# A change to a kernel

A Trainium2 kernel in raw Bass for eight cores. Each change is traced through the code before it is run; then its result is given, and at the end why.

## The inputs

From the reference program:

~~~python
kernel_name = 'mk_xattn_ffn_d4_seqx_r8_05b3f1'
~~~

The reference program's inputs, by name, type and shape, before any split over the cores:

~~~text
x: float32 [4, 256, 256]
ctx_2048: float32 [4, 256, 256]
itok_BxS_0_1023: int32 [4, 256]
itok_BxS_13_99985: int32 [4, 256]
mask_BxS2_bk0: bool [4, 256]
L0_ffn_w1: float32 [704, 256]
L0_ffn_w2: float32 [256, 704]
L0_ffn_w3: float32 [704, 256]
L1_ffn_router_w: float32 [8, 256]
L1_ffn_w1: float32 [8, 352, 256]
L1_ffn_w2: float32 [8, 256, 176]
L2_xattn_W_kvc: float32 [256, 64]
L2_xattn_W_dq: float32 [256, 96]
L2_xattn_W_uq: float32 [96, 2048]
L2_xattn_W_qr: float32 [96, 1024]
L2_xattn_W_uk: float32 [64, 2048]
L2_xattn_W_kr: float32 [64, 64]
L2_xattn_W_uv: float32 [64, 2048]
L2_xattn_W_o: float32 [2048, 256]
L2_ffn_gate_weight: float32 [32, 256]
L2_ffn_gate_up_proj: float32 [32, 192, 256]
L2_ffn_down_proj: float32 [32, 256, 96]
L3_ffn_Wq: float32 [256, 256]
L3_ffn_Wk: float32 [256, 256]
L3_ffn_Wv: float32 [256, 256]
L3_ffn_Wo: float32 [256, 256]
L3_ffn_w_ln1: float32 [256]
L3_ffn_w_ln2: float32 [256]
L3_ffn_Wr: float32 [8, 256]
L3_ffn_Wg: float32 [8, 512, 256]
L3_ffn_Wu: float32 [8, 512, 256]
L3_ffn_Wd: float32 [8, 256, 512]
~~~

## The kernel

This version passes the check below. Parts that the changes do not touch are left out, as marked.

~~~python
from contextlib import ExitStack
import numpy as np
import concourse.bass as bass
from concourse import mybir
F32 = mybir.dt.float32
BF16 = mybir.dt.bfloat16
F32R = mybir.dt.float32r
I32 = mybir.dt.int32
U8 = mybir.dt.uint8
ALU = mybir.AluOpType
ACT = mybir.ActivationFunctionType
AX = mybir.AxisListType
NCORES = 8
P = 128
B, S, D = 4, 256, 256
T = S
NT = T // P
# ... lines 18 to 35 left out
QUADS = NT * H2 // 4
QUADS3 = H3 // 4
MOES = {"moe1": dict(E=8, F=176, same=False), "moe2": dict(E=32, F=96, same=False), "moe3": dict(E=4, F=256, same=True)}
first = 0
for m in MOES.values():
    m["N"] = m["E"] * m["F"] // P
    m["first"] = first
    first += m["N"]
REST1 = MOES["moe1"]["F"] - P
ORDER1 = [e * (P + REST1) + f for some in (range(P), range(P, P + REST1)) for e in range(MOES["moe1"]["E"]) for f in some]
PIECES = 3
CHUNKS = first
RAW = 8
GATE_SLOTS = 3
DOWN_SLOTS = 10
GU_BANKS = 4
KEPT = 12
CB_BANKS = (4, 5, 6)
Y_FROM = 5
SHARE_FROM = 4
LEAD = {"moe1": 4, "moe2": 6, "moe3": 3}
LOADED_FIRST = RAW + 6
# ... lines 58 to 64 stand in the diff
XN_ALL = {n: i + (1 if n == "moe4" else NT) for n, i in XN_TILES.items()}
TURNED = {n: i for i, n in enumerate(n for n in NORMED if n not in ("fp8", "ffn0"))}
MOVED = {n: i for i, n in enumerate(n for n in TURNED if n != "moe3")}
MIXED = {n: i for i, n in enumerate((*MOES, "moe4"))}
WEIGHED = {n: i for i, n in enumerate(("moe3", "moe1", "moe2", "moe4"))}
CWT_BANK = {"moe3": 3, "moe1": 6, "moe2": 6}
PAIRED = {"moe1": 0}
PAIRED["moe2"] = PAIRED["moe1"] + -(-MOES["moe1"]["N"] // 2)
PAIRED["moe3"] = PAIRED["moe2"] + -(-MOES["moe2"]["N"] // 2)
SAVED = {n: i for i, n in enumerate(("attn1", "moe1", "attn2", "moe2", "moe3", "ln3"))}
IDLE = {"context": (6, 8), "ffn0": (6, 18), "turn0": (7, 6), "attn1": (1, 5), "moe1": (1, 6), "attn2": (3, 11), "moe2": (3, 11), "moe3": (3, 11), "attn3": (3, 17),
        "moe4": (3, 9)}
ROUTED = {n: i for i, n in enumerate(("moe1", "moe2", "moe4"))}
FILLS = {0: (("own", 4, 4), ("own", 5, 5)), 1: (("rope", 2, 7),), 2: (("own", 6, 7),), 3: (("own", 7, 7),), 4: (("rope", 3, 7),)}
FIRST_FILLS = (("own", 0, 4), ("rope", 0, 7), ("own", 1, 5), ("own", 2, 2), ("own", 3, 3), ("rope", 1, 6))
ALL_FILLS = FIRST_FILLS + tuple(f for i in sorted(FILLS) for f in FILLS[i])
ACT_FILLS = (("own", 2, 2), ("own", 3, 3))
DVE_FILLS = tuple(f for f in ALL_FILLS if f not in ACT_FILLS)
def fills_read(f):
    return DVE_FILLS.index(f) + 1
def chunk_moe(n):
    for name, m in MOES.items():
# ... lines 87 to 94 left out
        self.eng, self.sem, self.n = eng, sem, 0
# ... lines 96 to 100 left out
def build(nc, a, out):
    ctx = ExitStack()
    with ctx:
# ... lines 104 to 106 left out
        def sem(name):
            if name not in sems:
                sems[name] = ctx.enter_context(nc.semaphore(name))
            return sems[name]
        def arena(name, size, whole_dt=F32):
            whole = sb(name, [P, size // 4], whole_dt)
            end = [0]
            def piece(shape, dt=whole_dt, at=None):
                n = int(np.prod(shape[1:])) * mybir.dt.size(dt) // 4
                end[0] = end[0] if at is None else at // 4
                v = whole[0:shape[0], end[0]:end[0] + n]
                end[0] += n
                assert end[0] * 4 <= size, (name, end[0] * 4)
                v = v if dt == whole_dt else v.bitcast(dt)
                dims = [f"d{j}" for j in range(len(shape) - 1)]
                return v if len(dims) == 1 else v.rearrange(
                    f"p ({' '.join(dims)}) -> p {' '.join(dims)}", **dict(zip(dims, shape[1:])))
            return piece
        ps = ctx.enter_context(nc.psum_tensor("ps", [P, 8, 512], F32))
# ... lines 126 to 132 left out
        xnT = sb("xnT", [P, KD, T])
        x_hi, x_lo = (sb(n, [P, KD, T], F32R) for n in ("x_hi", "x_lo"))
# ... lines 135 to 140 left out
        rounding = sb("rounding", [P, 2])
        ones16 = sb("ones16", [1, P], BF16)
        zero16 = sb("zero16", [P, 512], BF16)
        ctxT = sb("ctxT", [P, KD, S])
        ctxTf = ctxT[:, :, :].rearrange("p k s -> p (k s)")
        ctx_sb = sb("ctx_sb", [P, KD, D])
        big = arena("big", 64 * 1024)
        w1T, w3T = (big([P, KD * F0]) for _ in range(2))
        w2T = big([FC0, NC0 * D])
        w1q, w3q = (big([P, KD, F0], BF16) for _ in range(2))
        w2q = big([FC0, NC0, D], BF16)
        WuqT, WukT, WuvT = big([P, H2, QC]), big([P, H2, KVC]), big([P, H2, KVC])
        Wo2 = big([P, H2, D])
        Wqr = big([QC, H2, R2])
        qs = [[big([P, 2, S], at=0 if j == 0 and p == 0 else None) for p in range(2)] for j in range(4)]
        E = [big([P, 4, S]) for _ in range(4)]
        ET = [big([P, 8, P]) for _ in range(2)]
        oT = [big([P, 8, P]) for _ in range(NT)]
        Wq3, Wk3 = (big([P, KD, H3 * HP3]) for _ in range(2))
        Wv3 = big([P, KD, D])
        Wo3 = big([P, QUADS3, D])
# ... lines 162 to 168 stand in the diff
        absolute = rounded([P, NC0 * D], at=0)
        q_hi, q_lo = rounded([P, 4, 2, S], at=0), rounded([P, 4, 2, S])
        small = arena("small", 16 * 1024)
        xq, xqT = small([P, NT, D], BF16), small([P, KD, T], BF16)
        ctxq = small([P, KD, S], BF16)
        ctxqf = ctxq.rearrange("p k s -> p (k s)")
        sg0, h0_first = small([P, 2, F0H]), small([P, 2, F0H])
        hq = [small([P, F0], BF16) for _ in range(NT)]
# ... lines 177 to 183 stand in the diff
        raw = sb("raw", [P, RAW, 3 * D])
        UNIT = KD * 512 + 2 * D
        units = [big([P, UNIT], at=4 * 1024), big([P, UNIT]), big([P, UNIT], at=40 * 1024)]
        early = len(units)
        units += [raw[:, 2 * j:2 * j + 2, :].rearrange("p r n -> p (r n)") for j in range(RAW // 2)]
        before_attn3 = len(units)
# ... lines 190 to 195 stand in the diff
        cwT, cwT3 = sb("cwT", [P, T], BF16), sb("cwT3", [P, T], BF16)
        amc, amx = (sb(n, [P, NT * KD]) for n in ("amc", "amx"))
        ds, qs8 = (sb(n, [P, 2, NT * KD]) for n in ("ds", "qs8"))
        dsx, dsw, qsx, qsw = ds[:, 0, :], ds[:, 1, :], qs8[:, 0, :], qs8[:, 1, :]
        amc_top, amc_diag = sb("amc_top", [4, 1]), sb("amc_diag", [4, 4])
        sxw = sb("sxw", [P, NT, KD, 2])
        wsum, wmean, wscale = (sb(n, [P, 3]) for n in ("wsum", "wmean", "wscale"))
        amr, deq, qsc, gsc, usc = (sb(n, [P, NT]) for n in ("amr", "deq", "qsc", "gsc", "usc"))
        amh, qsh, dqh = (sb(n, [P, NT]) for n in ("amh", "qsh", "dqh"))
        mask_words = sb("mask_words", [P, S // 4], I32)
        mask_all = mask_words[:, :].bitcast(U8)
        maskneg = sb("maskneg", [1, S], BF16)
        valid = sb("valid", [P, 1])
        mx1, es1, rs1 = (sb(n, [P, NT]) for n in ("mx1", "es1", "rs1"))
        logit, left = (sb(n, [P, NT, 48]) for n in ("logit", "left"))
        top, pick = (sb(n, [P, NT, 8]) for n in ("top", "pick"))
        rt = sb("rt", [P, NT])
        prob_ps, rest_ps = (ps[:, 7, at:at + 64].rearrange("p (t e) -> p t e", t=NT) for at in (64, 128))
        renorm_ps, sums_ps, out_ps = (ps[:, 7, at:at + NT * 8].rearrange("p (t e) -> p t e", t=NT) for at in (192, 224, 256))
        going_on = sb("going_on", [P, NT * 8])
        inv_ps = ps[:, 7, 288:288 + NT]
        prob, cw = sb("prob", [P, NT, 32]), sb("cw", [P, NT, 32])
# ... lines 218 to 222 left out
        absorbed = arena("absorbed", 12 * 1024)
        Aq, Aqr = absorbed([QC, H2, P]), absorbed([QC, H2, R2])
        owners2 = absorbed([P, 32, MOES["moe2"]["F"]], BF16, at=0)
# ... lines 226 to 263 left out
        def turned_cw(name):
            return bank16(CWT_BANK[name])[:, 2 * T:3 * T]
        def weighed(name, c):
            return ps[:, CB_BANKS[c // 2 % 3], c % 2 * T:(c % 2 + 1) * T]
# ... lines 268 to 273 left out
        def unit_parts(u):
            w = units[u % len(units)]
            return (w[:, 0:KD * 512].rearrange("p (k f) -> p k f", k=KD),
                    w[:, KD * 512:UNIT].rearrange("p (j d) -> p j d", j=2))
        block = ctx.enter_context(nc.Block())
        @block.sync
        def _(sp):
            def load(dst, name, sm):
                sp.dma_start(dst, a[name]).then_inc(sem(sm), 16)
# ... lines 283 to 289 left out
            sp.dma_start(mask_words[:, :], a["mask"].partition_broadcast(P).rearrange("p o t -> p (o t)")
# ... lines 291 to 305 left out
            def load_chunk(n):
                name, c = chunk_moe(n)
                if n >= RAW:
                    sp.wait_ge(sem("down_split"), n - RAW + 1)
                sp.dma_start(raw[:, n % RAW, 0:chunk_width(n)], a[f"{name}_w"][c]).then_inc(sem(f"raw{n % RAW}_loaded"), 16)
            for n in range(LOADED_FIRST):
                load_chunk(n)
            sp.wait_ge(sem("Aq_ready"), 2)
            sp.wait_ge(sem("Bo_ready"), 4)
            sp.wait_ge(sem("Aqr_ready"), 1)
            for dst, n in ((Wq3, "Wq3"), (Wk3, "Wk3"), (Wv3, "Wv3"), (Wo3, "Wo3")):
                load(dst, n, "attn3_loaded")
            for dst, n in ((wln1, "wln1"), (wln2, "wln2")):
                sp.dma_start(dst, a[n].partition_broadcast(P).rearrange("p o t -> p (o t)")).then_inc(sem("attn3_loaded"), 16)
            for n in range(LOADED_FIRST, CHUNKS):
                load_chunk(n)
            for u in range(UNITS):
                if u == 0:
                    sp.wait_ge(sem("attn2_y_ready"), QUADS)
                elif u == early:
                    sp.wait_ge(sem("down_split"), CHUNKS)
                elif u == before_attn3:
# ... lines 328 to 334 stand in the diff
        @block.gpsimd
        def _(pool):
            G = nc.gpsimd
            def inverse_root(name, to=rstd, n=NT):
                pool.wait_ge(sem("var_ready"), NORM[name] + 1)
                G.tensor_tensor(to[:, 0:n], rtmp[:, 0:n], neghalf[:, 0:n], ALU.pow).then_inc(sem("rstd_ready"), 1)
            def low_gate(n):
                width = gate_width(n)
                pool.wait_ge(sem("gate_hi_made"), n + 1)
                G.tensor_tensor(gate_lo[n % GATE_SLOTS][:, 0:width], raw[:, n % RAW, 0:width],
                                gate_hi[n % GATE_SLOTS][:, 0:width].bitcast(F32), ALU.subtract).then_inc(sem("gate_split"), 1)
            def low_down(n):
                pool.wait_ge(sem("down_hi_made"), n + 1)
                G.tensor_tensor(down_lo[n % DOWN_SLOTS], raw[:, n % RAW, gate_width(n):chunk_width(n)],
                                down_hi[n % DOWN_SLOTS].bitcast(F32), ALU.subtract).then_inc(sem("down_split"), 1)
            def first_low(n):
                for k in range(n, n + GATE_SLOTS):
                    low_gate(k)
                low_down(n)
            def low_parts(name, stop):
                m = MOES[name]
                for n in range(m["first"], m["first"] + m["N"]):
# ... lines 357 to 360 left out
            G.memset(neghalf[:, :], -0.5).then_inc(sem("filled"), 1)
            G.memset(wsum[:, :], 0.0).then_inc(sem("filled"), 1)
            G.memset(cw_parts[:, :, :], 0.0).then_inc(sem("filled"), 1)
            G.memset(mv[:, :, 2:3], LN_EPS).then_inc(sem("filled"), 1)
            G.memset(ones[:, :], 1.0).then_inc(sem("filled"), 1)
            G.memset(ones16[:, :], 1.0).then_inc(sem("filled"), 1)
            G.memset(zero16[:, :], 0.0).then_inc(sem("filled"), 1)
            G.memset(rounding[:, 0:1], ROUND)
            G.memset(rounding[:, 1:2], -ROUND).then_inc(sem("filled"), 1)
# ... lines 370 to 377 left out
            G.tensor_tensor(KT[:, :], KT[:, :], KT_sin, ALU.add).then_inc(sem("KT_ready"), 1)
            pool.wait_ge(sem("KT_hi_ready"), 1)
            G.tensor_tensor(KT_lo[:, :], KT[:, :], KT_hi[:, :].bitcast(F32), ALU.subtract).then_inc(sem("KT_split"), 1)
            inverse_root("attn2")
            for n, (_, j, _) in enumerate(ACT_FILLS):
                pool.wait_ge(sem("q_own_saved"), n + 1)
                q1 = qs[j][0][KVC:P, :, :]
                G.tensor_tensor(q1, q1, qcos[KVC:P, :].unsqueeze(1).to_broadcast([P - KVC, 2, S]), ALU.mult
                                ).then_inc(sem("q_own_turned"), 1)
            pool.wait_ge(sem("q_own_turned"), len(ACT_FILLS))
            for g in range(1, PAIRS // 2):
                pool.wait_ge(sem("q_fill_read"), fills_read(next(f for f in ALL_FILLS if f[:2] == ("rope", g))))
                for hp in (2 * g, 2 * g + 1):
                    q1, q2 = (q[KVC:P, :, :] for q in qs[hp % 4])
                    G.tensor_tensor(q1, q1, q2, ALU.add).then_inc(sem("q2_ready"), 1)
                pool.wait_ge(sem("q2_ready"), 2 * g + 2)
                for hp in (2 * g, 2 * g + 1):
                    pool.wait_ge(sem("q2_hi_ready"), hp + 1)
                    G.tensor_tensor(q_lo[:, hp % 4, :, :], qs[hp % 4][0], q_hi[:, hp % 4, :, :].bitcast(F32), ALU.subtract
                                    ).then_inc(sem("q2_split"), 1)
                pool.wait_ge(sem("q2_split"), 2 * g + 2)
            first_low(MOES["moe2"]["first"])
            inverse_root("moe2")
            low_parts("moe2", CHUNKS)
            inverse_root("moe3")
# ... lines 403 to 416 stand in the diff
            def high_gate(n):
                width = gate_width(n)
                act.wait_ge(sem(f"raw{n % RAW}_loaded"), 16 * (n // RAW + 1))
                if n >= GATE_SLOTS:
                    act.wait_ge(sem("gu_ready"), n - GATE_SLOTS + 1)
                A.copy(gate_hi[n % GATE_SLOTS][:, 0:width], raw[:, n % RAW, 0:width]).then_inc(sem("gate_hi_made"), 1)
            def high_down(n):
                if n >= DOWN_SLOTS:
                    act.wait_ge(sem("down_done"), n - DOWN_SLOTS + 1)
                A.copy(down_hi[n % DOWN_SLOTS], raw[:, n % RAW, gate_width(n):chunk_width(n)]).then_inc(sem("down_hi_made"), 1)
            def first_high(n):
                for k in range(n, n + GATE_SLOTS):
                    high_gate(k)
                high_down(n)
            def move_xnT(name, tiles=NT):
                act.wait_ge(sem("xn_turned"), KD * TURNED[name] + KD)
                A.copy(xnT[:, 1, 0:tiles * P], ps[:, 5, 0:tiles * P]).then_inc(sem("xnT_act"), 1)
            def save_x(name, tiles=NT):
                act.wait_ge(sem("xn_ready"), XN_ALL["attn3" if name == "ln3" else name])
                for t in range(tiles):
                    ins = A.copy(x[:, t, :], residual(name, t))
                ins.then_inc(sem("x_saved"), 1)
            def split_xT(name, tiles=NT):
                act.wait_ge(sem("xn_turned"), KD * TURNED[name] + KD)
                A.copy(x_hi[:, 1, 0:tiles * P], ps[:, 5, 0:tiles * P]).then_inc(sem("x_hi_act"), 1)
            def turn_back_cw(name):
                act.wait_ge(sem("cw_turned"), WEIGHED[name] + 1)
                A.copy(weights_row(name)[:, :], turned_cw(name)).then_inc(sem("cwT_made"), 1)
# ... lines 445 to 492 left out
            def move_Bo(q):
                act.wait_ge(sem("Bo_ready"), q + 1)
                A.copy(Bo[:, 2 * q:2 * q + 2, :].rearrange("p j d -> p (j d)"), ps[:, 2 + q % 2, :]).then_inc(sem("Bo_moved"), 1)
            for t in range(NT):
                act.wait_ge(sem("hq_turned"), 2 * t + 1)
                A.copy(hqT[t][:, 0:NC0 // 2, :].rearrange("p c t -> p (c t)"), bank16(4 * (1 - t))[0:FC0, 0:NC0 // 2 * P]
                       ).then_inc(sem("hqT_act"), 1)
            for t in range(NT):
                act.wait_ge(sem("Aq_ready"), t + 1)
                some = slice(t * H2 // 2, (t + 1) * H2 // 2)
                A.copy(Aq[:, some, 0:KVC], ps[0:QC, 6 + t, :].rearrange("p (h c) -> p h c", c=KVC)).then_inc(sem("Aq_moved"), 1)
# ... lines 504 to 508 left out
            A.copy(kvT[:, :], ps[0:KVC, 7, 0:S]).then_inc(sem("kvT_moved"), 1)
# ... lines 510 to 513 left out
            for t in range(NT):
                act.wait_ge(sem("e1_turned"), t + 1)
                A.copy(ET1[:, t, :], ps[:, t, S:2 * S]).then_inc(sem("et1_ready"), 1)
# ... lines 517 to 519 left out
            A.copy(kvc[:, :, :].rearrange("p t c -> p (t c)"), ps[:, 7, S:S + KD * KVC]).then_inc(sem("kvc_moved"), 1)
# ... lines 521 to 525 left out
            def moe_silu(name, stop=CHUNKS):
                m = MOES[name]
                side = 0 if m["same"] else 1
                for c in range(m["N"]):
# ... lines 530 to 532 left out
                    act.wait_ge(sem("gu_ready"), n + 1)
                    if c >= KEPT:
                        act.wait_ge(sem("h_made"), PAIRED[name] + (c - KEPT) // 2 + 1)
                    A.activation(kept_sg[:, c % KEPT, :], ps[:, bank, 0:T], ACT.Silu)
                    A.copy(kept_u[:, c % KEPT, :], ps[:, bank, side * T:(side + 1) * T]).then_inc(sem("sg_ready"), 1)
# ... lines 538 to 547 left out
            A.copy(KT_hi[:, :], KT[:, :]).then_inc(sem("KT_hi_ready"), 1)
# ... lines 549 to 551 left out
            A.copy(qcT[:, :], ps[0:QC, 7, 0:S]).then_inc(sem("latent_moved"), 1)
            def query_hi(g):
                for hp in (2 * g, 2 * g + 1):
# ... lines 555 to 557 left out
                    A.copy(q_hi[:, hp % 4, :, :], qs[hp % 4][0]).then_inc(sem("q2_hi_ready"), 1)
            def move_turned2(p):
                act.wait_ge(sem("attn_e_turned"), p + 1)
                if p >= 2:
                    act.wait_ge(sem("attn_o_done"), p - 1)
                half = slice(1, 2) if p >= SHARE_FROM else slice(0, 2)
                A.copy(ET[p % 2][:, 4 * half.start:8, :].rearrange("p j t -> p (j t)"),
                       ps[:, 4 + half.start:6, :].rearrange("p a n -> p (a n)")).then_inc(sem("attn_et_act"), 1)
            def query_hi_one(hp):
                act.wait_ge(sem("q2_ready"), hp + 1)
                A.copy(q_hi[:, hp, :, :], qs[hp][0]).then_inc(sem("q2_hi_ready"), 1)
            act.wait_ge(sem("down_done"), MOES["moe2"]["first"])
            query_hi_one(0)
            for f in ACT_FILLS:
                act.wait_ge(sem("q_filled"), ALL_FILLS.index(f) + 1)
                A.copy(qs[f[1]][0].rearrange("p h s -> p (h s)"), ps[:, f[2], :]).then_inc(sem("q_own_saved"), 1)
            query_hi_one(1)
            for i in range(QUADS + 3):
# ... lines 576 to 586 left out
                p = i - 3
                if 0 <= p < QUADS:
                    g, tt = p // 2, p % 2
                    act.wait_ge(sem("attn_o_done"), p + 1)
                    A.copy(oT[tt][:, 2 * g:2 * g + 2, :].rearrange("p j t -> p (j t)"), ps[:, 6, tt * T:(tt + 1) * T]
                           ).then_inc(sem("attn2_oT_ready"), 1)
                if i in (0, 2, 4):
                    query_hi(i // 2 + 1)
                if QUADS <= i + 1 < QUADS + GATE_SLOTS:
                    if i + 1 == QUADS:
                        act.wait_ge(sem("attn_s_ready"), QUADS)
                    high_gate(MOES["moe2"]["first"] + i + 1 - QUADS)
            m2 = MOES["moe2"]
            high_down(m2["first"])
            act.wait_ge(sem("q_filled"), len(ALL_FILLS))
            A.copy(owners2, owner[:, :].unsqueeze(2).to_broadcast([P, 32, MOES["moe2"]["F"]])).then_inc(sem("owners2_made"), 1)
            save_x("moe2")
            move_xnT("moe2")
            split_xT("moe2")
            route_exp("moe2", 32)
            moe_silu("moe2")
# ... lines 608 to 621 stand in the diff
            def move_keys(i):
                act.wait_ge(sem("attn3_q_moved"), i + 1)
                if i >= 2:
                    act.wait_ge(sem("attn_s_ready"), QUADS + i - 1)
                A.copy(k3[i % 2], ps[:, 6 + i % 2, P:P + S]).then_inc(sem("attn3_k_moved"), 1)
            def move_o3(p):
                act.wait_ge(sem("attn_o_done"), QUADS + p + 1)
                if p >= 2:
# ... lines 630 to 638 stand in the diff
                    hh = 4 * i + h
                    score = head_scores(i, h)
                    ins = A.activation(score, score, ACT.Exp, bias=nmx[:, i % 2, h:h + 1], scale=-1.0,
                                       accum_out=es3[:, hh:hh + 1])
                ins.then_inc(sem("attn_e_ready"), 1)
            def move_turned3(p):
                act.wait_ge(sem("attn_e_turned"), QUADS + p + 1)
                if p >= 2:
                    act.wait_ge(sem("attn_o_done"), QUADS + p - 1)
                A.copy(ET[p % 2][:, 4:8, :].rearrange("p j t -> p (j t)"), ps[:, 5, :]).then_inc(sem("attn_et_act"), 1)
            exp3(0)
# ... lines 650 to 655 stand in the diff
                if p + 1 == QUADS3 - 1:
                    exp3(p + 1)
                move_turned3(p)
                if 2 <= p + 1 < QUADS3 - 1:
                    exp3(p + 1)
            move_o3(QUADS3 - 2)
            move_o3(QUADS3 - 1)
            act.wait_ge(sem("xn_ready"), XN_ALL["moe4"])
            A.copy(xl[:, 0, :], ps[:, 7, 0:D]).then_inc(sem("xl_saved"), 1)
            move_xnT("moe4", 1)
            split_xT("moe4", 1)
            route_exp("moe4", E4, 1)
            for u in range(UNITS + 1):
                if u < UNITS:
                    act.wait_ge(sem("gu_ready"), CHUNKS + u + 1)
                    if u >= 2:
                        act.wait_ge(sem("h4_made"), u - 1)
                    A.activation(sg4[u % 2], ps[:, u % SLOT_BANKS4, 0:D], ACT.Silu).then_inc(sem("sg4_ready"), 1)
                if u >= 1:
# ... lines 675 to 684 stand in the diff
                for t in range(tiles):
                    pe.wait_ge(sem("xn_ready"), XN_TILES[name] + t + 1)
                    for k in range(KD):
                        ins = pe.transpose(ps[:, 6 - k, t * P:(t + 1) * P], xn[:, t, k * P:(k + 1) * P], ident[:, :])
                        if t == tiles - 1:
                            ins.then_inc(sem("xn_turned"), 1)
            def idle_products(name):
                bank, n = IDLE[name]
                for _ in range(n):
                    pe.matmul(ps[:, bank, :], ident16[:, :], zero16[:, :], start=True, stop=True)
            def residual_first(stream, tiles):
                pe.matmul(ps[:, 7, 0:tiles * D], ones16[:, :], zero16[0:1, 0:tiles * D], start=True, stop=False,
                          skip_group_check=True)
                for t in range(tiles):
                    pe.matmul(ps[:, 7, t * D:(t + 1) * D], ident[:, :], stream[:, t, :], start=False, stop=False,
                              skip_group_check=True)
            def wait_xnT(name):
                pe.wait_ge(sem("xnT_act"), MOVED[name] + 1)
                pe.wait_ge(sem("xnT_dve"), MOVED[name] + 1)
            def turn16(name, bank):
                pe.wait_ge(sem(f"{name}_xq_ready"), 1)
                for k in range(KD):
                    for t in range(NT):
                        at = (k * NT + t) * P
                        ins = pe.transpose(bank16(bank)[:, at:at + P], xq[:, t, k * P:(k + 1) * P], ident16[:, :])
# ... lines 710 to 762 left out
            def turn_hq(t):
                pe.wait_ge(sem(f"hq{t}_ready"), 1)
                for c in range(NC0):
                    half, at = c // (NC0 // 2), c % (NC0 // 2) * P
                    ins = pe.transpose(bank16(4 * (1 - t) + half)[0:FC0, at:at + P], hq[t][:, c * FC0:(c + 1) * FC0],
# ... lines 768 to 850 left out
            def moe_matmuls(name):
                m = MOES[name]
                def gate_up(c):
# ... lines 854 to 858 left out
                    for j in range(len(hi)):
                        passes = [(w, v, k) for w, v in ((hi, x_hi), (lo, x_hi), (hi, x_lo)) for k in range(KD)]
                        for i, (w, v, k) in enumerate(passes):
                            if v is x_lo and c == 0:
                                pe.wait_ge(sem("x_split"), KD * MIXED[name] + k + 1)
                            ins = pe.matmul(ps[:, c % GU_BANKS, j * T:(j + 1) * T], w[j][:, k, :], v[:, k, :],
                                            start=(i == 0), stop=(i == len(passes) - 1))
                    ins.then_inc(sem("gu_ready"), 1)
                def down(c):
# ... lines 868 to 871 left out
                    for h, w in ((h_hi, hi), (h_hi, lo), (h_lo, hi)):
                        if h is h_lo:
                            pe.wait_ge(sem("h_ready"), PAIRED[name] + i + 1)
                        for t in range(NT):
                            at = c % 2 * T + t * P
                            ins = pe.matmul(ps[:, 7, t * D:(t + 1) * D], h[i % 2][:, at:at + P], w,
                                            start=False, stop=False, skip_group_check=True)
                    ins.then_inc(sem("down_done"), 1)
# ... lines 880 to 893 left out
                for c in range(m["N"]):
# ... lines 895 to 898 left out
                    down(c)
# ... lines 900 to 916 left out
            def fill2(f):
                kind, j, bank = f
                before = [g for g in ALL_FILLS[:ALL_FILLS.index(f)] if g[2] == bank]
# ... lines 920 to 933 left out
            for i in range(QUADS + 4):
# ... lines 935 to 966 left out
                if 0 <= p < QUADS:
# ... lines 968 to 974 left out
                    for e in range(2):
                        o = ps[e * KVC:(e + 1) * KVC, 6, tt * T:(tt + 1) * T].rearrange("p (j t) -> p j t", t=P)
                        for c in range(KD):
                            ins = pe.matmul(o, kvc[:, c, :], turned[:, e::2, c, :], start=(c == 0), stop=(c == KD - 1))
                    ins.then_inc(sem("attn_o_done"), 1)
# ... lines 980 to 982 left out
                for p in range(i - 3) if i == Y_FROM else range(i - 4, i - 3):
                    if i >= Y_FROM and p < QUADS:
                        tt = p % 2
                        pe.wait_ge(sem("attn2_oT_ready"), p + 1)
                        for k in (p // 2 * 2, p // 2 * 2 + 1):
                            ins = pe.matmul(ps[:, 7, tt * D:(tt + 1) * D], oT[tt][:, k, :], Bo[:, k, :], start=False,
                                            stop=False, skip_group_check=True)
# ... lines 990 to 1004 left out
                    pe.wait_ge(sem("attn3_k_moved"), i - 1)
# ... lines 1006 to 1017 left out
                pe.wait_ge(sem("attn3_k_moved"), i + 1)
# ... lines 1019 to 1045 left out
                    pe.wait_ge(sem("attn3_k_moved"), QUADS3)
                    residual_first(xl, 1)
                else:
                    pe.wait_ge(sem("attn3_oT_ready"), p)
# ... lines 1050 to 1053 left out
                ins.then_inc(sem("attn_o_done"), 1)
            def project3(p):
                pe.wait_ge(sem("attn3_oT_ready"), p + 1)
                pe.matmul(ps[:, 7, 0:D], o3T[p % 2], Wo3[:, p, :], start=False, stop=False, skip_group_check=True
                          ).then_inc(sem("attn3_y_ready"), 1)
            scores3(0)
            scores3(1)
            values3()
            queries_keys(2)
            queries_keys(3)
            for i in range(2, QUADS3 + 2):
                turn_probs3(i - 2)
                if i < QUADS3:
                    scores3(i)
                    outputs3(i - 2)
                if 3 <= i <= QUADS3:
                    project3(i - 3)
            for p in range(QUADS3 - 2, QUADS3):
                outputs3(p)
                project3(p)
            idle_products("moe4")
            turn_xn("moe4", 1)
            router("moe4", router4, E4, 1)
# ... lines 1077 to 1083 stand in the diff
                                    stop=(i == len(passes) - 1))
                ins.then_inc(sem("gu_ready"), 1)
            def turn_h4(u):
                pe.wait_ge(sem("h4_made"), u + 1)
                if u >= 2:
                    pe.wait_ge(sem("moe4_hT_ready"), u - 1)
                for j in range(2):
# ... lines 1091 to 1101 stand in the diff
            gate_up4(0)
            gate_up4(1)
            pe.wait_ge(sem("cw_ready"), WEIGHED["moe4"] + 1)
            pe.matmul(ps[:, 7, 0:D], ones16[:, :], zero16[0:1, 0:D], start=True, stop=False, skip_group_check=True)
            for u in range(UNITS + 1):
                if u + 2 < UNITS:
                    gate_up4(u + 2)
                if u < UNITS:
                    turn_h4(u)
                if u >= 1:
                    down4(u - 1)
        @block.vector
        def _(dve):
            ch = Chain(dve, sem("dve_steps"))
            V = nc.vector
            def norm_stats(name, src, square=False, tiles=range(NT)):
                for t in tiles:
                    ch.do(V.bn_stats(stats[:, t, :], src(t)))
                ch.sync()
                for t in tiles:
                    ch.do(V.bn_aggr(mv[:, t, 0:2], stats[:, t, :]))
                ch.sync()
# ... lines 1124 to 1138 left out
            def to_mean0(src):
                def one(t):
                    return V.tensor_scalar(xn[:, t, :], src(t), mv[:, t, 0:1], rstd[:, t:t + 1], ALU.subtract, ALU.mult)
# ... lines 1142 to 1150 left out
            def split_xT(name, tiles=NT):
                some = slice(0, tiles * P)
                dve.wait_ge(sem("xn_turned"), KD * TURNED[name] + 1)
                V.tensor_copy(x_hi[:, 0, some], ps[:, 6, some]).then_inc(sem("x_hi_dve"), 1)
                dve.wait_ge(sem("x_hi_dve"), MIXED[name] + 1)
                for k in range(KD):
                    if k:
                        dve.wait_ge(sem("x_hi_act"), MIXED[name] + 1)
                    V.tensor_tensor(x_lo[:, k, some], ps[:, 6 - k, some], x_hi[:, k, some].bitcast(F32), ALU.subtract
                                    ).then_inc(sem("x_split"), 1)
            def round_fp8(dst, v, scratch):
# ... lines 1162 to 1167 left out
                return V.tensor_tensor(dst, v, scratch, ALU.subtract)
# ... lines 1169 to 1206 left out
            V.tensor_copy(xqT.rearrange("p k t -> p (k t)"), bank16(0)[:, 0:KD * T]).then_inc(sem("fp8_xqT_ready"), 1)
# ... lines 1208 to 1235 left out
            V.tensor_scalar(xq.rearrange("p t d -> p (t d)"), xnf, ROUND, None, ALU.subtract).then_inc(sem("ffn0_xq_ready"), 1)
            clip_weights(1)
            dve.wait_ge(sem("ffn0_xq_turned"), 1)
            V.tensor_copy(xqT.rearrange("p k t -> p (k t)"), bank16(1)[:, 0:KD * T]).then_inc(sem("ffn0_xqT_ready"), 1)
            clip_weights(2)
            dve.wait_ge(sem("wr_clipped"), 3)
            V.tensor_scalar(w2q.rearrange("p c d -> p (c d)"), w2T, ROUND, None, ALU.subtract).then_inc(sem("w2q_ready"), 1)
# ... lines 1243 to 1252 left out
            ch.do(V.tensor_scalar(cw[:, :, 0], tge[:, 1, :], -1.0, 1.0, ALU.mult, ALU.add))
            for e in range(1, E_TOK - 1):
                ch.do(V.tensor_tensor(cw[:, :, e], tge[:, e, :], tge[:, e + 1, :], ALU.subtract))
            ch.do(V.tensor_copy(cw[:, :, E_TOK - 1], tge[:, E_TOK - 1, :]))
            ch.sync()
            dve.wait_ge(sem("filled"), 3)
            V.tensor_copy(cw_part(0, E_TOK, NT), cw[:, :, 0:E_TOK]).then_inc(sem("cw_ready"), 1)
# ... lines 1260 to 1278 left out
            V.tensor_scalar(hq[1], h0f[1], ROUND, None, ALU.subtract).then_inc(sem("hq1_ready"), 1)
# ... lines 1280 to 1289 left out
            V.tensor_scalar(maskneg[:, :], mask_all[0:1, :], 1.0, -16.0 * NEG, ALU.subtract, ALU.mult
# ... lines 1291 to 1303 left out
            V.tensor_scalar(segl[:, :], segf[:, :], float(LOOKBACK), None, ALU.subtract).then_inc(sem("Ak_ready"), 1)
# ... lines 1305 to 1333 left out
            def normed_cw(name, E_, miss, n):
                ch.do(V.scalar_tensor_tensor(cw[:, 0:n, 0:E_], left[:, 0:n, 0:E_], miss, prob_ps[:, 0:n, 0:E_],
                                             ALU.is_equal, ALU.mult))
                ch.sync()
                ch.do(V.tensor_reduce(rt[:, 0:n], cw[:, 0:n, 0:E_], AX.X, ALU.add))
# ... lines 1339 to 1342 left out
                if name not in MOES:
                    V.tensor_tensor(cw[:, 0:n, 0:E_], cw[:, 0:n, 0:E_], spread_rt, ALU.mult).then_inc(sem("cw_ready"), 1)
# ... lines 1345 to 1347 left out
                ch.do(V.tensor_tensor(rest, cw[:, 0:n, 0:E_], spread_rt, ALU.mult))
                ch.do(V.tensor_tensor(cw_part(0, E_, n), cw[:, 0:n, 0:E_], spread_rt, ALU.mult))
                ch.sync()
                ch.do(V.tensor_tensor(rest, rest, cw_part(0, E_, n), ALU.subtract))
# ... lines 1352 to 1354 left out
                V.tensor_tensor(cw_part(2, E_, n), rest, cw_part(1, E_, n), ALU.subtract).then_inc(sem("cw_ready"), 1)
# ... lines 1356 to 1358 left out
            def route_top2(name, n=NT):
# ... lines 1360 to 1370 left out
                V.tensor_tensor(prob[:, 0:n, 0:E_], lg, top[:, 0:n, 0:1].to_broadcast([P, n, E_]), ALU.subtract
# ... lines 1372 to 1376 left out
            def route_threshold(name):
# ... lines 1378 to 1385 left out
                V.tensor_tensor(prob[:, :, :], lg, rt[:, :].unsqueeze(2).to_broadcast([P, NT, E_]), ALU.subtract
# ... lines 1387 to 1415 left out
            def moe_hidden(name):
                m = MOES[name]
                for i in range(pairs(name)):
                    n, some = PAIRED[name] + i, min(2, m["N"] - 2 * i)
                    prod = ps[:, CB_BANKS[i % 3], 0:some * T]
# ... lines 1421 to 1429 left out
                    if i >= 2:
                        dve.wait_ge(sem("down_done"), m["first"] + 2 * i - 2)
                    V.tensor_copy(h_hi[i % 2][:, 0:some * T], prod).then_inc(sem("h_hi_ready"), 1)
                    dve.wait_ge(sem("h_hi_ready"), n + 1)
                    V.tensor_tensor(h_lo[i % 2][:, 0:some * T], prod, h_hi[i % 2][:, 0:some * T].bitcast(F32), ALU.subtract
                                    ).then_inc(sem("h_ready"), 1)
                dve.wait_ge(sem("down_done"), m["first"] + m["N"])
# ... lines 1437 to 1475 left out
            def read_fill2(f):
                kind, j, bank = f
                dve.wait_ge(sem("q_filled"), ALL_FILLS.index(f) + 1)
# ... lines 1479 to 1489 left out
            def query_lo(hp):
                dve.wait_ge(sem("q2_hi_ready"), hp + 1)
                V.tensor_tensor(q_lo[:, hp % 4, :, :], qs[hp % 4][0], q_hi[:, hp % 4, :, :].bitcast(F32), ALU.subtract
                                ).then_inc(sem("q2_split"), 1)
            own0, rope0, own1, _, _, rope1 = FIRST_FILLS
# ... lines 1495 to 1504 left out
            dve.wait_ge(sem("q_filled"), ALL_FILLS.index(rope1) + 1)
# ... lines 1506 to 1526 left out
                    dve.wait_ge(sem("attn_o_done"), p - 1)
# ... lines 1528 to 1546 left out
            for t in range(NT):
                ch.do(V.tensor_scalar(ps[:, t, 0:D], after_moe3(t), mv[:, t, 0:1], rstd[:, t:t + 1], ALU.subtract, ALU.mult))
# ... lines 1549 to 1577 left out
                    dve.wait_ge(sem("attn_o_done"), QUADS + p - 1)
# ... lines 1579 to 1584 left out
                          ).then_inc(sem("attn3_v_moved"), 1)
            for p in range(QUADS3):
                if p + 1 == QUADS3 - 1:
                    row_max3(p + 1)
                probs3(p)
                if p == 0:
                    move_queries(2)
                    move_queries(3)
                elif p + 1 < QUADS3 - 1:
                    row_max3(p + 1)
                if p < QUADS3 - 2:
                    move_turned3(p)
            move_turned3(QUADS3 - 2)
            move_turned3(QUADS3 - 1)
            dve.wait_ge(sem("attn3_y_ready"), QUADS3)
            own = range(1)
            def xl_tile(t):
                return ps[:, 7, t * D:(t + 1) * D]
            norm_stats("moe4", xl_tile, square=True, tiles=own)
            normed("moe4", lambda t: V.scalar_tensor_tensor(xn[:, t, :], xl_tile(t), rstd[:, t:t + 1], wln2,
                                                            ALU.mult, ALU.mult), own)
# ... lines 1606 to 1619 stand in the diff
                    ch.do(V.tensor_tensor(x[:, 0, :], x[:, 0, :], xl[:, 0, :], ALU.add))
                    ch.sync()
            dve.wait_ge(sem("down_done"), CHUNKS + UNITS)
            V.tensor_tensor(xn[:, 0, :], ps[:, 7, 0:D], x[:, 0, :], ALU.add).then_inc(sem("out_ready"), 1)
def _shared(i):
    c = np.ascontiguousarray
    def inner(w):
        w = np.swapaxes(w, -1, -2)
        s = w.shape
        return c(np.swapaxes(w.reshape(*s[:-2], s[-2] // P, P, s[-1]), -3, -2))
    def chunks(g, u, d):
        side = [inner(w.reshape(-1, P, D)).reshape(-1, P, D) for w in (g, u) if w is not None]
        return c(np.concatenate(side + [np.swapaxes(d, 1, 2).reshape(-1, P, D)], 2))
    def unit_chunks(g, u, d):
        side = [inner(w.reshape(UNITS, 2 * P, D)) for w in (g, u)]
        gu = np.concatenate(side, 3).reshape(UNITS, P, -1)
        down = np.swapaxes(d, 1, 2).reshape(UNITS, 2, P, D).transpose(0, 2, 1, 3).reshape(UNITS, P, -1)
        return c(np.concatenate([gu, down], 2))
    def heads(w, h):
        return c(w.reshape(w.shape[0], h, -1).transpose(2, 1, 0))
    def padded(w):
        some = np.zeros((*w.shape[:-1], H3, HP3), w.dtype)
# ... lines 1642 to 1646 left out
    return {
        "w1T": inner(i["L0_ffn_w1"]).reshape(P, -1), "w3T": inner(i["L0_ffn_w3"]).reshape(P, -1),
        "w2T": c(i["L0_ffn_w2"].T.reshape(NC0, FC0, D).transpose(1, 0, 2)).reshape(FC0, -1),
# ... lines 1650 to 1653 left out
        "moe3_w": chunks(ctx, None, ctx), "moe4_w": unit_chunks(i["L3_ffn_Wg"], i["L3_ffn_Wu"], i["L3_ffn_Wd"]),
        "Wkvc": inner(i["L2_xattn_W_kvc"].T), "Wdq": inner(i["L2_xattn_W_dq"].T),
# ... lines 1656 to 1659 left out
        "Wo3": c(padded(i["L3_ffn_Wo"]).T.reshape(QUADS3, P, D).transpose(1, 0, 2)),
# ... lines 1661 to 1672 left out
def _own(i, core):
# ... lines 1674 to 1682 left out
    return {
        "x": tiles(i["x"][b]), "tok": tiles(i["itok_BxS_13_99985"][b]), "seg": tiles(i["itok_BxS_0_1023"][b]),
        "ctx": c(ctx.reshape(KD, P, D).transpose(1, 0, 2)),
        "ctxT": c(ctx.T.reshape(KD, P, S).transpose(1, 0, 2)),
# ... lines 1687 to 1702 left out
~~~

## The check

Each version is built for the chip and then run in the instruction-level simulator with its race detector on. The run must end, and the outputs must be finite and agree with the reference within bounds. A version can fail by a data race, a semaphore race, a deadlock, NaN or inf, wrong values, a read of memory that it has not written, or a refusal by the build. The simulator fills memory that was never written with NaN and refuses most reads of bytes that still belong to an earlier tile. The race detector takes semaphore waits and drains, with what follows from them, as order. Queue order serves between TensorE's matmuls and transposes, except in the row-tile case below; on another engine it does not order a compute instruction's write after an earlier compute instruction's read, whatever the distance. It also counts as data races, when nothing orders them, two engines on one PSUM bank and 32-partition quadrant, reads included; two matmuls from different row tiles of one tiling mode into one bank and quadrant; and two Pool instructions in which different Q7 cores both read or both write the same 16 partitions, the cores being counted from each operand's start partition. A wait on an engine's compute instruction covers its earlier compute instructions. Most reads of SBUF or PSUM bytes last written under another tensor's name are refused, padding included.

## Change 1, to the kernel above

~~~diff
--- before.py
+++ after.py
@@ -58,7 +58,12 @@
 E4, F4 = 8, 512
 UNITS = E4 * F4 // (2 * P)
 SPLIT4 = 4
+DOWN4 = 3
+LOW4 = 2
+DVE_LOW4 = (7, 10, 13)
 SLOT_BANKS4 = 3
+POOL_LOW4 = [("gate", u) for u in range(SPLIT4)] + [("down", u) for u in range(LOW4)] + [
+    ("gate", u) for u in range(SPLIT4, UNITS) if u not in DVE_LOW4]
 NORM = {n: i for i, n in enumerate(("fp8", "ffn0", "attn1", "moe1", "attn2", "moe2", "moe3", "ln3", "attn3", "moe4"))}
 NORMED = {n: i for i, n in enumerate(n for n in NORM if n != "ln3")}
 XN_TILES = {n: NT * i for n, i in NORMED.items()}
@@ -162,7 +167,7 @@
         wln1, wln2 = big([P, D]), big([P, D])
         v3 = big([P, NT, H3, HP3], at=0)
         kept_sg, kept_u = big([P, KEPT, T], at=16 * 1024), big([P, KEPT, T])
-        rounded = arena("rounded", 41 * 1024, F32R)
+        rounded = arena("rounded", 44 * 1024, F32R)
         h_hi, h_lo = ([rounded([P, 2 * T]) for _ in range(2)] for _ in range(2))
         down_hi, down_lo = ([rounded([P, D]) for _ in range(DOWN_SLOTS)] for _ in range(2))
         gate_hi, gate_lo = ([rounded([P, 2 * D]) for _ in range(GATE_SLOTS)] for _ in range(2))
@@ -177,7 +182,6 @@
         hqT = [small([FC0, NC0, P], BF16) for _ in range(NT)]
         E1, ET1 = small([P, NT, S], at=0), small([P, NT, S])
         sg4, h4 = ([small([P, T], at=0 if j == 0 and n == 0 else None) for j in range(2)] for n in range(2))
-        hT4 = [small([P, 2, P], at=10 * 1024 if j == 0 else None) for j in range(2)]
         o3T = [small([P, P]) for _ in range(2)]
         k3 = [small([P, S], at=0 if j == 0 else None) for j in range(2)]
         q3 = [small([P, 4, P]) for _ in range(2)]
@@ -190,6 +194,8 @@
         units += [big([P, UNIT], at=16 * 1024 if j == 0 else None) for j in range(4)]
         gu4_hi = [rounded([P, KD, 512], at=0 if j == 0 else None) for j in range(SPLIT4)]
         gu4_lo = [rounded([P, KD, 512]) for _ in range(SPLIT4)]
+        d4_hi, d4_lo = ([rounded([P, 2, D]) for _ in range(n)] for n in (DOWN4, LOW4))
+        hT4_hi, hT4_lo = ([rounded([P, 2, P]), v[:, :, P:T]] for v in (x_hi, x_lo))
         owner = sb("owner", [P, 32], BF16)
         owners1 = sb("owners1", [P, MOES["moe1"]["E"], REST1], BF16)
         cw_parts = sb("cw_parts", [P, NT, P], BF16)
@@ -328,7 +334,7 @@
                     sp.wait_ge(sem("attn_o_done"), QUADS + QUADS3)
                 elif u >= len(units):
                     sp.wait_ge(sem("down_done"), CHUNKS + u - len(units) + 1)
-                sp.dma_start(units[u % len(units)], a["moe4_w"][u]).then_inc(sem(f"unit{u % len(units)}_loaded"), 16)
+                sp.dma_start(units[u % len(units)], a["moe4_w"][u]).then_inc(sem(f"unit{u % before_attn3}_loaded"), 16)
             sp.wait_ge(sem("out_ready"), 1)
             sp.dma_start(out, xn[:, 0, :]).then_inc(sem("stored"), 16)
             sp.wait_ge(sem("stored"), 16)
@@ -403,14 +409,19 @@
             low_parts("moe3", CHUNKS)
             inverse_root("ln3")
             inverse_root("attn3", rstd2)
-            def low_parts4(units):
-                for u in units:
-                    pool.wait_ge(sem("gu4_hi_made"), u + 1)
-                    G.tensor_tensor(gu4_lo[u % SPLIT4], unit_parts(u)[0], gu4_hi[u % SPLIT4].bitcast(F32), ALU.subtract
-                                    ).then_inc(sem("gu4_split"), 1)
-            low_parts4(range(SPLIT4))
+            def low_gate4(u):
+                pool.wait_ge(sem("gu4_hi_made"), u + 1)
+                G.tensor_tensor(gu4_lo[u % SPLIT4], unit_parts(u)[0], gu4_hi[u % SPLIT4].bitcast(F32), ALU.subtract
+                                ).then_inc(sem("pool4_low"), 1)
+            for u in range(SPLIT4):
+                low_gate4(u)
+            for u in range(LOW4):
+                pool.wait_ge(sem("d4_hi_made"), u + 1)
+                G.tensor_tensor(d4_lo[u], unit_parts(u)[1], d4_hi[u].bitcast(F32), ALU.subtract).then_inc(sem("pool4_low"), 1)
             inverse_root("moe4", n=1)
-            low_parts4(range(SPLIT4, UNITS))
+            for u in range(SPLIT4, UNITS):
+                if u not in DVE_LOW4:
+                    low_gate4(u)
         @block.scalar
         def _(act):
             A = nc.scalar
@@ -608,14 +619,19 @@
             save_x("moe3")
             split_xT("moe3")
             moe_silu("moe3")
-            def high_part4(u):
-                act.wait_ge(sem(f"unit{u % len(units)}_loaded"), 16 * (u // len(units) + 1))
+            def high_gate4(u):
+                act.wait_ge(sem(f"unit{u % before_attn3}_loaded"), 16 * (u // before_attn3 + 1))
                 if u >= SPLIT4:
                     act.wait_ge(sem("gu_ready"), CHUNKS + u - SPLIT4 + 1)
                 A.copy(gu4_hi[u % SPLIT4], unit_parts(u)[0]).then_inc(sem("gu4_hi_made"), 1)
+            def high_down4(u):
+                act.wait_ge(sem(f"unit{u % before_attn3}_loaded"), 16 * (u // before_attn3 + 1))
+                if u >= DOWN4:
+                    act.wait_ge(sem("down_done"), CHUNKS + u - DOWN4 + 1)
+                A.copy(d4_hi[u % DOWN4], unit_parts(u)[1]).then_inc(sem("d4_hi_made"), 1)
             act.wait_ge(sem("down_done"), CHUNKS)
-            high_part4(0)
-            high_part4(1)
+            high_gate4(0)
+            high_gate4(1)
             save_x("ln3", 1)
             A.copy(xl[:, 0, :], ps[:, 0, 0:D]).then_inc(sem("xl_saved"), 1)
             move_xnT("attn3")
@@ -630,9 +646,9 @@
                     act.wait_ge(sem("attn3_y_ready"), p - 1)
                 A.copy(o3T[p % 2], ps[:, 6, 0:P]).then_inc(sem("attn3_oT_ready"), 1)
             move_keys(0)
-            high_part4(2)
+            high_gate4(2)
             move_keys(1)
-            high_part4(3)
+            high_gate4(3)
             def exp3(i):
                 act.wait_ge(sem("attn_max_ready"), QUADS + i + 1)
                 for h in range(4):
@@ -650,6 +666,8 @@
             exp3(1)
             move_keys(2)
             move_keys(3)
+            for u in range(DOWN4):
+                high_down4(u)
             for p in range(QUADS3):
                 if p >= 2:
                     move_o3(p - 2)
@@ -675,10 +693,12 @@
                     act.wait_ge(sem("moe4_h_turned"), u)
                     if u >= 3:
                         act.wait_ge(sem("down_done"), CHUNKS + u - 2)
-                    A.copy(hT4[(u - 1) % 2].rearrange("p j t -> p (j t)"), ps[:, 3 + (u - 1) % 2, 0:D]
-                           ).then_inc(sem("moe4_hT_ready"), 1)
+                    A.copy(hT4_hi[(u - 1) % 2], ps[:, 3 + (u - 1) % 2, 0:D].rearrange("p (j t) -> p j t", j=2)
+                           ).then_inc(sem("moe4_hT_hi"), 1)
                 if u + SPLIT4 < UNITS:
-                    high_part4(u + SPLIT4)
+                    high_gate4(u + SPLIT4)
+                if DOWN4 <= u + 1 < UNITS:
+                    high_down4(u + 1)
         @block.tensor
         def _(pe):
             def turn_xn(name, tiles=NT):
@@ -1077,7 +1097,10 @@
             def gate_up4(u):
                 if u >= SLOT_BANKS4:
                     pe.wait_ge(sem("h4_made"), u - SLOT_BANKS4 + 1)
-                pe.wait_ge(sem("gu4_split"), u + 1)
+                if u in DVE_LOW4:
+                    pe.wait_ge(sem("dve4_low"), DVE_LOW4.index(u) + 1)
+                else:
+                    pe.wait_ge(sem("pool4_low"), POOL_LOW4.index(("gate", u)) + 1)
                 passes = [(v, w, k) for v, w in ((x_hi, gu4_hi), (x_lo, gu4_hi), (x_hi, gu4_lo)) for k in range(KD)]
                 for i, (v, w, k) in enumerate(passes):
                     ins = pe.matmul(ps[:, u % SLOT_BANKS4, :], v[:, k, 0:P], w[u % SPLIT4][:, k, :], start=(i == 0),
@@ -1091,11 +1114,16 @@
                     ins = pe.transpose(ps[:, 3 + u % 2, j * P:(j + 1) * P], h4[u % 2][:, j * P:(j + 1) * P], ident[:, :])
                 ins.then_inc(sem("moe4_h_turned"), 1)
             def down4(u):
-                _, d = unit_parts(u)
                 pe.wait_ge(sem("moe4_hT_ready"), u + 1)
-                for j in range(2):
-                    ins = pe.matmul(ps[:, 7, 0:D], hT4[u % 2][:, j, :], d[:, j, :], start=False, stop=False,
-                                    skip_group_check=True)
+                if u < LOW4:
+                    pe.wait_ge(sem("pool4_low"), POOL_LOW4.index(("down", u)) + 1)
+                else:
+                    pe.wait_ge(sem("d4_split"), u - LOW4 + 1)
+                d_hi, d_lo = d4_hi[u % DOWN4], d4_lo[u % LOW4]
+                for v, w in ((hT4_hi, d_hi), (hT4_hi, d_lo), (hT4_lo, d_hi)):
+                    for j in range(2):
+                        ins = pe.matmul(ps[:, 7, 0:D], v[u % 2][:, j, :], w[:, j, :], start=False, stop=False,
+                                        skip_group_check=True)
                 ins.then_inc(sem("down_done"), 1)
             pe.wait_ge(sem("x_split"), KD * len(MOES) + KD)
             pe.wait_ge(sem("x_hi_act"), MIXED["moe4"] + 1)
@@ -1606,14 +1634,34 @@
             move_xnT("moe4", 1)
             split_xT("moe4", 1)
             route_top2("moe4", 1)
-            for u in range(UNITS):
-                dve.wait_ge(sem("gu_ready"), CHUNKS + u + 1)
-                dve.wait_ge(sem("sg4_ready"), u + 1)
-                if u >= 2:
-                    dve.wait_ge(sem("moe4_h_turned"), u - 1)
-                e = u * 2 * P // F4
-                V.scalar_tensor_tensor(h4[u % 2], ps[:, u % SLOT_BANKS4, D:2 * D], cw[:, 0, e:e + 1], sg4[u % 2],
-                                       ALU.mult, ALU.mult).then_inc(sem("h4_made"), 1)
+            def turned_low4(u):
+                dve.wait_ge(sem("moe4_hT_hi"), u + 1)
+                V.tensor_tensor(hT4_lo[u % 2], ps[:, 3 + u % 2, 0:D].rearrange("p (j t) -> p j t", j=2),
+                                hT4_hi[u % 2].bitcast(F32), ALU.subtract).then_inc(sem("moe4_hT_ready"), 1)
+            def low_down4(u):
+                dve.wait_ge(sem("d4_hi_made"), u + 1)
+                dve.wait_ge(sem("down_done"), CHUNKS + u - LOW4 + 1)
+                V.tensor_tensor(d4_lo[u % LOW4], unit_parts(u)[1], d4_hi[u % DOWN4].bitcast(F32), ALU.subtract
+                                ).then_inc(sem("d4_split"), 1)
+            def low_gate4(u):
+                dve.wait_ge(sem("gu4_hi_made"), u + 1)
+                V.tensor_tensor(gu4_lo[u % SPLIT4], unit_parts(u)[0], gu4_hi[u % SPLIT4].bitcast(F32), ALU.subtract
+                                ).then_inc(sem("dve4_low"), 1)
+            for u in range(UNITS + 1):
+                if u < UNITS:
+                    dve.wait_ge(sem("gu_ready"), CHUNKS + u + 1)
+                    dve.wait_ge(sem("sg4_ready"), u + 1)
+                    if u >= 2:
+                        dve.wait_ge(sem("moe4_h_turned"), u - 1)
+                    e = u * 2 * P // F4
+                    V.scalar_tensor_tensor(h4[u % 2], ps[:, u % SLOT_BANKS4, D:2 * D], cw[:, 0, e:e + 1], sg4[u % 2],
+                                           ALU.mult, ALU.mult).then_inc(sem("h4_made"), 1)
+                if u >= 1:
+                    turned_low4(u - 1)
+                if LOW4 <= u < UNITS:
+                    low_down4(u)
+                if u + 3 in DVE_LOW4:
+                    low_gate4(u + 3)
                 if u == 2:
                     dve.wait_ge(sem("x_saved"), SAVED["ln3"] + 1)
                     dve.wait_ge(sem("xl_saved"), 2)
~~~

### Trace

1. The hunks in order.
 - Constants: DOWN4, LOW4, DVE_LOW4 and the list POOL_LOW4.
 - Arena `rounded`: 41 to 44 KiB.
 - Arena `small`: the `hT4` line goes, which had the only `at=10 * 1024` before `o3T`.
 - New pieces `d4_hi`, `d4_lo`, `hT4_hi`, `hT4_lo` in `rounded`, `x_hi`, `x_lo`.
 - SP: the unit semaphores go modulo `before_attn3`.
 - Pool: gate low parts and two down low parts on `pool4_low`.
 - Act: `high_gate4`, `high_down4`, and a hi copy of the turned h.
 - PE: split waits and six down matmuls per unit.
 - DVE: `turned_low4`, `low_down4`, `low_gate4`, with one more loop trip.

2. Space in `rounded`. `gu4_hi` is 4 x 4096 = 16384 bytes, and `gu4_lo` another 16384, ending at 32768. `d4_hi` is 3 x 2048, ending at 38912; `d4_lo` is 2 x 2048, ending at 43008. The comprehension over `(x_hi, x_lo)` makes two pieces of 1024, ending at 45056 = 44 x 1024. The assert `end[0] * 4 <= size` holds with equality. The whole SBUF total cannot be formed; growth is 3 KiB.

3. Unit semaphores. `early` is 3, plus 4 raw units makes `before_attn3` 7, and `len(units)` 11. Can two loads on one semaphore be in flight together? Load 7 (unit0) follows `attn_o_done` at QUADS + QUADS3, which needs Act's exps, issued after the waits of `high_gate4(0..3)`. Loads 8, 9 and 10 are covered likewise. Load 11 (unit4) waits for `down_done` CHUNKS+1. `down4(0)` needs Act's hi copy in trip 1, behind `high_gate4(4)` of trip 0. Load 14 (unit0) waits for down 3, whose hi copy is in trip 4, behind `high_gate4(7)` of trip 3, which waited for 32. The second wait on a unit in `high_down4` asks a value Act has already seen. No two loads overlap on a counter.

4. Low-part counts. POOL_LOW4 gives gates 0..3 values 1..4, downs 0 and 1 values 5 and 6, then gates 4, 5, 6, 8, 9, 11, 12, 14, 15. Pool issues exactly that order, with `inverse_root` between on another semaphore. DVE makes gates 7, 10 and 13 in trips 4, 7 and 10. Gate 7 needs `gu4_hi_made` 8, made in Act trip 3 after `gu_ready` CHUNKS+4, so `gu4_lo[3]` is free. PE needs it in its trip 5. Counts agree.

5. Down parts. First trip: `high_down4(0..2)` fill three slots ahead of the attention loop. DVE trip 2, `low_down4(2)`, waits for `down_done` CHUNKS+1; `down4(0)` needs `turned_low4(0)`, done in DVE trip 1, so no cycle. Last, `low_down4(15)` in trip 15 waits for CHUNKS+14, that is `down4(13)`, whose `turned_low4(13)` was in trip 14 and `low_down4(13)` in trip 13. Act's `high_down4(u + 1)` in trip u waits for down u-2, which needs only DVE work up to trip u-1. These finish.

6. Banks 3 and 4. Act reads, then DVE reads the same bank after `moe4_hT_hi` u+1; PE's `turn_h4(u + 2)` waits for `moe4_hT_ready` u+1. The two readers are never together. Slot reuse of `hT4_hi` is closed by Act's `down_done` CHUNKS+u-2, and of `hT4_lo` through the same wait followed by `moe4_hT_hi`.

7. `x_hi[:, :, P:T]` and `x_lo[:, :, P:T]` as slot 1. For moe4, `split_xT("moe4", 1)` and `v[:, k, 0:P]` touch columns 0..127 only. The last readers of the upper half are moe3's matmuls, and Act passed `down_done` CHUNKS before any of this. The halves are disjoint in use.

8. The removed line in `small`. `piece` moves `end[0]` only when `at` is given; otherwise it continues. Before: `hT4` occupied 10240 to 12288, so `o3T` lay at 12288 to 13312. Now the preceding pieces are `sg4` and `h4`, four of 1024 bytes from 0, ending at 4096. So `o3T[0]` is 4096..4608 and `o3T[1]` is 4608..5120.

9. What else lies there? `k3` has `at=0`: 0..2048. `q3` follows, two of 4 x 128 x 4 = 2048 bytes: `q3[0]` 2048..4096, `q3[1]` 4096..6144. So both `o3T` slots fall inside `q3[1]`. All three belong to attention 3. Do their lives overlap?

10. Act moves keys 0 to 3 and PE waits `attn3_k_moved` for QUADS3, so QUADS3 = 4. The bodies of `scores3` and `move_queries` are left out; the printed `k3[i % 2]` and the two-slot `q3` make slot 1 the queries of quads 1 and 3. PE's order in the loop:
 - i = 2: `turn_probs3(0)`, `scores3(2)`, `outputs3(0)`, which raises `attn_o_done` to QUADS+1.
 - i = 3: `turn_probs3(1)`, `scores3(3)`, `outputs3(1)`, `project3(0)`.
 
 `scores3(3)` reads `q3[1]`, filled by `move_queries(3)` in DVE trip p = 0.

11. Act's order: trip 0 `move_turned3(0)`; trip 1 `move_turned3(1)`, `exp3(2)`; trip 2 `move_o3(0)`, then `exp3(3)`. `move_o3(0)` waits for `attn_o_done` QUADS+1 and then runs `A.copy(o3T[p % 2], ps[:, 6, 0:P])`, writing 4096..4608. Does any earlier Act wait cover `scores3(3)`? `move_turned3(1)` waits for `attn_e_turned` QUADS+2, raised by `turn_probs3(1)`, ahead of `scores3(3)` in PE's queue. `exp3(2)` waits for `attn_max_ready` QUADS+3, of quad 2. The wait that would cover quad 3 is in `exp3(3)`, issued after `move_o3(0)`.

12. In the other direction, does PE wait for the Act write before `scores3(3)`? That would not help, since the queries would already be destroyed; `attn3_oT_ready` is asked for first in `outputs3(1)` and `project3(0)`, after it. So the copy into the first head's queries of quad 3 and the matmul reading them have no order between them. `o3T[1]`, written by `move_o3(1)` in Act trip 3, comes after `exp3(3)` and is harmless.

13. Forecast. The split, the counters and the new slots hold. The fault is the moved `o3T`, whose slot 0 now shares bytes 4096..4608 of `small` with `q3[1]`. The detector should report Act's write in `move_o3(0)` against PE's read in `scores3(3)` as a data race. If Act lands first, quad 3's scores would also be wrong, but the missing order is met first.

Verdict before the run: it fails with a data race (chance of passing: 4 in 100).

### Result

The version failed with a data race.

~~~text
RaceCondition: Single-core race (core 0)
WRITE(small) without proper synchronization with prior op READ(small) which is PE instruction #1321, but this WRITE is only synchronized with PE instructions through #1320.
Prior Instruction I-3025 :  PE Matmult wait:S[attn3_k_moved]>=4 out=[dt.float32@ps_set+1024:[[4096, 128], [1, 256]]] in=[dt.float32@small_set+256:[[4096, 128], [1, 256]], dt.float32@small_set+1024:[[4096, 128], [1, 128]]] start_tensor_calc=True stop_tensor_calc=True tile_size=(128, 128) tile_position=(0, 0) 
Current Instruction I-1073 : ACT TensorCopy wait:S[attn_o_done]>=9 out=[dt.float32@small_set+1024:[[4096, 128], [1, 128]]] in=[dt.float32@ps_set+3072:[[4096, 128], [1, 128]]]  update:S[attn3_oT_ready]++1
~~~

## Trying a fix

Step 11 found it: the ACT write at element 1024 of `small` (byte 4096), after `attn_o_done` >= 9, is `move_o3(0)`; PE #1321, waiting for `attn3_k_moved` >= 4, is `scores3(3)` reading `q3[1]`. `o3T` needs its old start, byte 12288, back; a wait would come too late for the loop's order.

~~~diff
--- before.py
+++ after.py
@@ -183,5 +183,5 @@
         E1, ET1 = small([P, NT, S], at=0), small([P, NT, S])
         sg4, h4 = ([small([P, T], at=0 if j == 0 and n == 0 else None) for j in range(2)] for n in range(2))
-        o3T = [small([P, P]) for _ in range(2)]
+        o3T = [small([P, P], at=12 * 1024 if j == 0 else None) for j in range(2)]
         k3 = [small([P, S], at=0 if j == 0 else None) for j in range(2)]
         q3 = [small([P, 4, P]) for _ in range(2)]
~~~

`o3T` again takes bytes 12288 to 13312, as in the passing kernel, clear of `q3[1]`, which ends at 6144. `k3` sets its own start and `q3` follows it, so neither moves, and the arena stays under 16384. No count changes. The remaining risk is a fault in the moe4 loop that the early stop hid; the slot reuse and the waits there recount cleanly. Chance of passing: 88 in 100.

The patched version passed the check.

The pass confirms that moving `o3T` off `q3[1]` clears the race; the patched version was not run on a chip. The patch cures the fault, adds no order and gives up no part of the change. "a wait would come too late for the loop's order" is too strong: the `attn_max_ready` wait of `exp3(3)` could likely stand before `move_o3(0)`. Assigning the read to `scores3(3)` rests on its left-out body.

## Why change 1 failed

The rule, from the code of `piece` and the check: without `at=`, a piece starts where the one before it ends, and a write by one engine over bytes that another engine's instruction still reads needs a wait or a drain that puts it after the last such read. Before the change, `hT4` with its explicit start kept `o3T` beyond `q3`, so these lines needed no such wait. The Trainium skill's page "Trainium Architecture — The Big Picture" says that engines synchronize only through semaphores, so on a chip the copy could destroy live queries; no chip run shows it.

The trace in hindsight. Steps 8 to 11 hold and decided the case. Step 10 leaned on the left-out bodies of `scores3` and `move_queries` for the use of `q3[1]`; the message bears that use out for quad 3.

The trace named no second fault, and none showed. The patched version keeps all that steps 2 to 7 cleared, among it the exact 45056-byte fit, the shared unit semaphores, the low-part counts and the halves of `x_hi` and `x_lo`. Its pass supports them in the simulator only.

To carry over. When a piece of a cursor-based arena is removed, resized or given another start, recompute the byte range of each following piece that has no `at=`, and compare it with pieces live at the same time. For each new overlap, find the wait or drain that puts the write after the old contents' last read.
